# A change to a kernel

A Trainium2 kernel in raw Bass. Each change is traced through the code before it is run; then its result is given, and at the end why.

## The inputs

The reference program's inputs, by name, type and shape:

~~~text
x: float32 [50000, 128]
src: int32 [25000]
dst: int32 [25000]
edge_attr_32: float32 [25000, 32]
node_vec: float32 [50000]
L0_gnn_mW1: float32 [290, 128]
L0_gnn_mb1: float32 [128]
L0_gnn_mW2: float32 [128, 128]
L0_gnn_mb2: float32 [128]
L0_gnn_uW1: float32 [257, 128]
L0_gnn_ub1: float32 [128]
L0_gnn_uW2: float32 [128, 128]
L0_gnn_ub2: float32 [128]
L0_gnn_ln_gamma: float32 [128]
L0_gnn_ln_beta: float32 [128]
~~~

## The kernel

This version passes the check below.

~~~python
from contextlib import ExitStack
import concourse.bass as bass
from concourse import mybir
P = 128
H = 128
EDGE_DIM = 32
NODES = 50000
EDGES = 25000
EPS = 1e-5
E_TILES = 4
E_STEP = E_TILES * P
EDGE_STEPS = -(-EDGES // E_STEP)
EDGES_PAD = EDGE_STEPS * E_STEP
N_TILES = 8
N_STEP = N_TILES * P
NODE_STEPS = -(-NODES // N_STEP)
NODES_PAD = NODE_STEPS * N_STEP
DUMMY = NODES_PAD
TABLE_ROWS = NODES_PAD + P
ROW = 1 + H
FEAT = 1 + EDGE_DIM + 1
SRC_ROW = 1 + EDGE_DIM + ROW
RING = 4
NEAR = 1024
EDGES_AHEAD, X_AHEAD = 3, 4
PIECES = 2
SCATTER_LAG = 5
NODE_LAG = 6
X_ON_VECTOR = 3
X_TILES_AT = (4, 6, 8)[:X_ON_VECTOR]
X_EARLY = 2
N_PARTS = 9 * N_TILES
PART_GROUPS = 1 + -(-NODE_STEPS // N_TILES)
MAGIC = 0x5F3759DF
C_IDENT, C_LOWER, C_DUMMY, C_PLACE = 0, P, 2 * P, 2 * P + 1
EDGE_COLS = EDGES_PAD // P
C_COLS = C_PLACE + EDGE_COLS
WHOLE, EDGES_ONLY, NODES_ONLY = "whole", "edges", "nodes"
def wait(eng, semaphore, count):
    if isinstance(count, int) and count <= 0:
        return
    eng.wait_ge(semaphore, count)
def wait_apart(eng, semaphore, count, passed):
    if isinstance(count, int) and count <= 0:
        return
    eng.wait_ge(semaphore, count)
    eng.sem_inc(passed, 1)
class Step:
    def __init__(self, n, phase, quarter):
        self.n = n
        self.slot = phase % RING
        self.fills4 = quarter + phase // RING
        self.half = phase % 2
        self.fills2 = 2 * quarter + phase // 2
class Iteration:
    def __init__(self, mode, phase, quarter):
        self.mode = mode
        self.phase, self.quarter = phase, quarter
        self.n = RING * quarter + phase
        self.edges, self.nodes = mode != NODES_ONLY, mode != EDGES_ONLY
        self.lag = NODE_LAG if mode == WHOLE else 2
    def _step(self, shift, steps, present):
        n = self.n + shift
        if not present or (isinstance(n, int) and not 0 <= n < steps):
            return None
        return Step(n, self.phase + shift, self.quarter)
    def edge(self, shift):
        return self._step(shift, EDGE_STEPS, self.edges)
    def node(self, shift):
        return self._step(shift - self.lag, NODE_STEPS, self.nodes)
    def clearing(self, shift):
        return self._step(shift, NODE_STEPS, self.edges)
    def edges_upto(self, shift):
        if not self.edges:
            return EDGE_STEPS
        n = self.n + shift + 1
        return min(max(n, 0), EDGE_STEPS) if isinstance(n, int) else n
    def nodes_upto(self, shift):
        if not self.nodes:
            return 0
        n = self.n - self.lag + shift + 1
        return min(max(n, 0), NODE_STEPS) if isinstance(n, int) else n
    def stats_before(self):
        return self.n + (EDGE_STEPS if self.mode == NODES_ONLY else 0)
PIPELINES = {WHOLE: (NODE_LAG + 4, EDGE_STEPS - 2, NODE_STEPS + NODE_LAG + 3),
             EDGES_ONLY: (SCATTER_LAG + 4, EDGE_STEPS - 2, EDGE_STEPS + SCATTER_LAG),
             NODES_ONLY: (8, NODE_STEPS - 1, NODE_STEPS + 5)}
def run_pipeline(eng, mode, body):
    first, last, total = PIPELINES[mode]
    first = -(-first // RING)
    last = last // RING
    for n in range(first * RING):
        body(Iteration(mode, n % RING, n // RING))
    with eng.Fori(first, last) as quarter:
        for phase in range(RING):
            body(Iteration(mode, phase, quarter))
    for n in range(last * RING, total):
        body(Iteration(mode, n % RING, n // RING))
def gnn_layer(nc, rows, ends, dst_place, attr, node_vec, mW1, mb1, mW2, mb2, uW1, ub1, uW2, ub2,
              gamma, beta, consts, out):
    f32, bf16, i32 = mybir.dt.float32, mybir.dt.bfloat16, mybir.dt.int32
    ALU, ACT, AX = mybir.AluOpType, mybir.ActivationFunctionType, mybir.AxisListType
    ends_v = ends.rearrange("(s p t) c -> s p (t c)", p=P, t=E_TILES)
    dst_v = dst_place.rearrange("(s n) -> s n", n=E_STEP)
    attr_v = attr.rearrange("(s p t) f -> s p t f", p=P, t=E_TILES)
    rows_v = rows.rearrange("(s p j) f -> s p j f", p=P, j=N_TILES)
    out_v = out.rearrange("(s p j) f -> s p j f", p=P, j=N_TILES)
    table = nc.dram_tensor("table", (TABLE_ROWS, H), f32, kind="Internal").ap()
    table_v = table[0:NODES_PAD, :].rearrange("(s p j) f -> s p j f", p=P, j=N_TILES)
    ctx = ExitStack()
    with ctx:
        def sb(name, shape, dt=f32):
            return ctx.enter_context(nc.sbuf_tensor(name, shape, dt))
        def pb(name, shape, dt=f32):
            return ctx.enter_context(nc.psum_tensor(name, shape, dt))
        def sem(name):
            return ctx.enter_context(nc.semaphore(name))
        const = sb("const_sb", [P, C_COLS])
        ident, lower = const[:, C_IDENT:C_IDENT + P], const[:, C_LOWER:C_LOWER + P]
        dummy_row, place = const[:, C_DUMMY:C_DUMMY + 1], const[:, C_PLACE:C_PLACE + EDGE_COLS]
        ident_b = sb("ident_b", [P, P], bf16)
        w_src, w_dst, w_feat = sb("w_src", [P, H]), sb("w_dst", [P, H]), sb("w_feat", [FEAT, H])
        w_node, w_agg, w_msg, w_msg_t = sb("w_node", [P, H]), sb("w_agg", [P, H]), sb("w_msg", [P, H]), sb("w_msg_t", [P, H])
        w_fold, w_out = sb("w_fold", [P, H]), sb("w_out", [P, H])
        mb1_col, ub1_col, mb2_col, w_coord_col = (sb(n, [P, 1]) for n in ("mb1_col", "ub1_col", "mb2_col", "w_coord_col"))
        gamma_b, beta_b = sb("gamma_b", [P, 1, H]), sb("beta_b", [P, 1, H])
        bias_rest = sb("bias_rest", [1, 2, 3, H])
        bias_part = sb("bias_part", [1, 2, 3, H], bf16)
        bias_rows = sb("bias_rows", [96, 2, H], bf16)
        ones_rows = sb("ones_rows", [96, P], bf16)
        coord = sb("coord", [P, NODE_STEPS, N_TILES])
        coord_rest = sb("coord_rest", [P, NODE_STEPS, N_TILES])
        coord_part = sb("coord_part", [P, NODE_STEPS, N_TILES, 3, 3], bf16)
        wc_part = sb("wc_part", [P, 3], bf16)
        wc_rest = sb("wc_rest", [P, 3])
        wc_cols = sb("wc_cols", [P, N_TILES, N_TILES, 3, 3], bf16)
        wc_rows = sb("wc_rows", [N_PARTS, N_TILES, H], bf16)
        coord_t = sb("coord_t", [N_PARTS, NODE_STEPS, P], bf16)
        zeros = sb("zeros", [P, N_TILES, H])
        dst_all = sb("dst_all", [P, EDGE_COLS], i32)
        off_place, off_square = sb("off_place", [P, EDGE_COLS]), sb("off_square", [P, EDGE_COLS])
        off_most, off_max, near = sb("off_most", [P, 1]), sb("off_max", [1, 1]), sb("near", [1, 1], i32)
        end_idx = [sb(f"end_idx{b}", [P, E_TILES, 2], i32) for b in range(RING)]
        dst_row = [sb(f"dst_row{b}", [P, E_STEP], i32) for b in range(RING)]
        src_in = [sb(f"src_in{b}", [P, E_TILES, SRC_ROW]) for b in range(RING)]
        dst_in = [sb(f"dst_in{b}", [P, E_TILES, ROW]) for b in range(RING)]
        ends_norm = [sb(f"ends_norm{b}", [P, 2 * E_TILES, H]) for b in range(2)]
        ends_t, feat_t = sb("ends_t", [P, 2 * E_STEP]), sb("feat_t", [FEAT, E_STEP])
        hidden_e, msg, sums = sb("hidden_e", [P, E_STEP]), sb("msg", [P, E_STEP]), [sb(f"sums{b}", [P, E_TILES, H]) for b in range(RING)]
        equal = [sb(f"equal{b}", [P, E_TILES, P]) for b in range(RING)]
        upto, own_off = sb("upto", [P, E_TILES]), sb("own_off", [P, E_TILES])
        row_off = sb("row_off", [P, E_TILES])
        table_row = [sb(f"table_row{b}", [P, E_TILES], i32) for b in range(RING)]
        x_in = [sb(f"x_in{b}", [P, N_TILES, ROW]) for b in range(RING)]
        agg_in = [sb(f"agg_in{b}", [P, N_TILES, H]) for b in range(2)]
        x_norm = [sb(f"x_norm{b}", [P, N_TILES, H]) for b in range(2)]
        x_beta = [sb(f"x_beta{b}", [P, N_TILES, H]) for b in range(2)]
        h_t = [sb(f"h_t{b}", [P, N_STEP]) for b in range(2)]
        hidden_n = sb("hidden_n", [P, N_STEP])
        y_norm = [sb(f"y_norm{b}", [P, N_TILES, H]) for b in range(2)]
        scaled = sb("scaled", [P, N_TILES, H])
        y_out = [sb(f"y_out{b}", [P, N_TILES, H]) for b in range(2)]
        NS = 3 * N_TILES
        stats = sb("stats", [P, NS, 6])
        s_add, s_sub, s_m2, s_m2s, s_sq, var = (
            sb(n, [P, NS]) for n in ("s_add", "s_sub", "s_m2", "s_m2s", "s_sq", "var"))
        guess, halley, root_a, root_b, root_c, root_d, newton_a, newton_b = (
            sb(n, [P, NS]) for n in ("guess", "halley", "root_a", "root_b", "root_c", "root_d", "newton_a", "newton_b"))
        rstd = [sb(f"rstd{b}", [P, NS]) for b in range(RING)]
        minus = [sb(f"minus{b}", [P, NS]) for b in range(RING)]
        ps_t = pb("ps_t", [P, N_STEP])
        ps_hid = pb("ps_hid", [P, N_STEP])
        ps_upd = pb("ps_upd", [P, N_STEP])
        ps_e = pb("ps_e", [P, E_STEP])
        ps_f = pb("ps_f", [P, E_STEP])
        sp_passed, pool_passed = sem("sp_passed"), sem("pool_passed")
        consts_loaded, weights_loaded = sem("consts_loaded"), sem("weights_loaded")
        zeros_made, dummies_cleared = sem("zeros_made"), sem("dummies_cleared")
        cleared = [sem(f"cleared{b}") for b in range(RING)]
        near_known = sem("near_known")
        off_most_ready, off_row_ready = sem("off_most_ready"), sem("off_row_ready")
        weights_multiplied, weights_copied = sem("weights_multiplied"), sem("weights_copied")
        setup_ops, setup_ready, bias_spread = sem("setup_ops"), sem("setup_ready"), sem("bias_spread")
        parts_ready, parts_transposed, parts_copied = sem("parts_ready"), sem("parts_transposed"), sem("parts_copied")
        edge_loaded = [sem(f"edge_loaded{b}") for b in range(RING)]
        gathered = [sem(f"gathered{b}") for b in range(RING)]
        x_loaded = [sem(f"x_loaded{b}") for b in range(RING)]
        agg_loaded = [sem(f"agg_loaded{b}") for b in range(2)]
        stored = [sem(f"stored{b}") for b in range(2)]
        feat_joined, ends_norm_ready = sem("feat_joined"), sem("ends_norm_ready")
        ends_transposed, ends_copied = sem("ends_transposed"), sem("ends_copied")
        hidden_e_summed, hidden_e_ready = sem("hidden_e_summed"), sem("hidden_e_ready")
        msg_summed, msg_ready = sem("msg_summed"), sem("msg_ready")
        equal_ready, rows_ready, row_ops = sem("equal_ready"), sem("rows_ready"), sem("row_ops")
        sums_summed, sums_ready = sem("sums_summed"), sem("sums_ready")
        scattered = sem("scattered")
        x_beta_ready, x_norm_ready, x_norm_rest_ready = sem("x_beta_ready"), sem("x_norm_ready"), sem("x_norm_rest_ready")
        x_transposed, x_copied = sem("x_transposed"), sem("x_copied")
        hidden_n_summed, hidden_n_ready = sem("hidden_n_summed"), sem("hidden_n_ready")
        update_summed, y_norm_ready = sem("update_summed"), sem("y_norm_ready")
        scaled_ready, out_ready = sem("scaled_ready"), sem("out_ready")
        stat_ops, rstd_ready = sem("stat_ops"), sem("rstd_ready")
        block = ctx.enter_context(nc.Block())
        def near_flag(eng):
            eng.wait_ge(near_known, 1)
            return eng.value_load(near[0:1, 0:1], min_val=0, max_val=1)
        N_WEIGHTS = 16
        @block.sync
        def _(sp):
            sp.dma_start(dst_all[:, :], dst_place.rearrange("(p j) -> p j", p=P)).then_inc(consts_loaded, 16)
            sp.dma_start(const[:, :], consts).then_inc(consts_loaded, 16)
            def transfer(dst, source, done):
                each = N_TILES // PIECES
                for piece in range(PIECES):
                    part = slice(piece * each, (piece + 1) * each)
                    sp.dma_start(dst[:, part, :], source[:, part, :]).then_inc(done, 16)
            def load_edges(s):
                b = s.slot
                wait_apart(sp, gathered[b], s.fills4 * 32 * E_TILES, sp_passed)
                wait_apart(sp, rows_ready, s.n - RING + 1, sp_passed)
                wait_apart(sp, ends_transposed, s.n - RING + 1, sp_passed)
                sp.dma_start(end_idx[b][:, :, :].rearrange("p t c -> p (t c)"), ends_v[s.n]).then_inc(edge_loaded[b], 16)
                sp.dma_start(dst_row[b][:, :], dst_v[bass.ds(s.n, 1), :].broadcast_to([P, E_STEP])).then_inc(edge_loaded[b], 16)
                sp.dma_start(src_in[b][:, :, 1:1 + EDGE_DIM], attr_v[s.n]).then_inc(edge_loaded[b], 16)
            def load_nodes(k):
                b = k.slot
                wait_apart(sp, x_norm_ready, k.n - RING + 1, sp_passed)
                wait_apart(sp, x_norm_rest_ready, k.n - RING + 1, sp_passed)
                wait_apart(sp, x_beta_ready, k.n - RING + 1, sp_passed)
                transfer(x_in[b], rows_v[k.n], x_loaded[b])
            def clear(block):
                wait_apart(sp, cleared[block.slot], 16 * PIECES * block.fills4, sp_passed)
                transfer(table_v[block.n], zeros, cleared[block.slot])
            def body(it):
                if it.mode == EDGES_ONLY and isinstance(it.n, int) and it.n == 0:
                    with sp.Fori(0, NODE_STEPS // RING) as quarter:
                        for phase in range(RING):
                            clear(Step(RING * quarter + phase, phase, quarter))
                    for n in range(NODE_STEPS // RING * RING, NODE_STEPS):
                        clear(Step(n, n % RING, n // RING))
                if it.mode == WHOLE and (block := it.clearing(0)):
                    clear(block)
                if k := it.node(0):
                    b = k.half
                    reach = k.n + 2 if it.mode == WHOLE else EDGE_STEPS
                    wait_apart(sp, scattered, 16 * E_TILES * (min(reach, EDGE_STEPS) if isinstance(reach, int) else reach), sp_passed)
                    wait_apart(sp, hidden_n_summed, k.n - 1, sp_passed)
                    transfer(agg_in[b], table_v[k.n], agg_loaded[b])
                if k := it.node(-3):
                    b = k.half
                    wait_apart(sp, out_ready, k.n + 1, sp_passed)
                    transfer(out_v[k.n], y_out[b], stored[b])
                if (k := it.node(3)) and not (isinstance(k.n, int) and k.n < X_AHEAD):
                    load_nodes(k)
                if (s := it.edge(2)) and not (isinstance(s.n, int) and s.n < EDGES_AHEAD):
                    load_edges(s)
            for n in range(EDGES_AHEAD):
                load_edges(Step(n, n, 0))
            sp.wait_ge(zeros_made, 1)
            sp.dma_start(table[DUMMY:TABLE_ROWS, :], zeros[:, 0, :]).then_inc(dummies_cleared, 16)
            for n in range(X_AHEAD):
                load_nodes(Step(n, n, 0))
            flag = near_flag(sp)
            with sp.If(flag > 0):
                run_pipeline(sp, WHOLE, body)
            with sp.Else():
                run_pipeline(sp, EDGES_ONLY, body)
                run_pipeline(sp, NODES_ONLY, body)
            for b in range(2):
                sp.wait_ge(stored[b], 16 * PIECES * ((NODE_STEPS + 1 - b) // 2))
        @block.gpsimd
        def _(pool):
            nc.gpsimd.memset(zeros[:, :, :], 0.0).then_inc(zeros_made, 1)
            def gather(s, t, side, dst):
                nc.gpsimd.indirect_dma_start(
                    out=dst, out_offset=None, in_=rows,
                    in_offset=bass.IndirectOffsetOnAxis(ap=end_idx[s.slot][:, t, side:side + 1], axis=0),
                ).then_inc(gathered[s.slot], 16)
            def body(it):
                new, old = it.edge(0), it.edge(-SCATTER_LAG)
                if new:
                    wait_apart(pool, edge_loaded[new.slot], (new.fills4 + 1) * 48, pool_passed)
                    wait_apart(pool, ends_norm_ready, new.n - RING + 1, pool_passed)
                    wait_apart(pool, ends_transposed, new.n - RING + 1, pool_passed)
                for t in range(E_TILES):
                    if old:
                        if t == 0:
                            wait_apart(pool, sums_ready, old.n + 1, pool_passed)
                            wait_apart(pool, rows_ready, old.n + 1, pool_passed)
                            if isinstance(old.n, int) and old.n == 0:
                                pool.wait_ge(dummies_cleared, 16)
                            if it.mode == WHOLE:
                                if near_clear := it.clearing(1 - SCATTER_LAG):
                                    wait_apart(pool, cleared[near_clear.slot], 16 * PIECES * (near_clear.fills4 + 1), pool_passed)
                                if isinstance(old.n, int) and old.n == 0:
                                    pool.wait_ge(cleared[0], 16 * PIECES)
                            elif isinstance(old.n, int) and old.n == 0:
                                for b in range(RING):
                                    pool.wait_ge(cleared[b], 16 * PIECES * len(range(b, NODE_STEPS, RING)))
                        wait_apart(pool, scattered, 16 * (E_TILES * old.n + t), pool_passed)
                        nc.gpsimd.indirect_dma_start(
                            out=table, out_offset=bass.IndirectOffsetOnAxis(ap=table_row[old.slot][:, t:t + 1], axis=0),
                            in_=sums[old.slot][:, t, :], in_offset=None, compute_op=ALU.add,
                        ).then_inc(scattered, 16)
                    if new:
                        gather(new, t, 0, src_in[new.slot][:, t, 1 + EDGE_DIM:SRC_ROW])
                        gather(new, t, 1, dst_in[new.slot][:, t, :])
            flag = near_flag(pool)
            with pool.If(flag > 0):
                run_pipeline(pool, WHOLE, body)
            with pool.Else():
                run_pipeline(pool, EDGES_ONLY, body)
            pool.wait_ge(scattered, 16 * E_TILES * EDGE_STEPS)
        @block.tensor
        def _(pe):
            def cols(t):
                return slice(t * P, (t + 1) * P)
            pe.wait_ge(consts_loaded, 32)
            pe.wait_ge(off_most_ready, 1)
            nc.tensor.transpose(ps_f[0:1, 0:P], off_most[:, :], ident).then_inc(off_row_ready, 1)
            pe.wait_ge(weights_loaded, 16 * N_WEIGHTS)
            nc.tensor.transpose(ps_e[:, 0:P], w_msg[:, :], ident).then_inc(weights_multiplied, 1)
            pe.wait_ge(weights_copied, 1)
            nc.tensor.matmul(ps_hid[:, 0:P], w_msg_t[:, :], w_agg[:, :], start=True, stop=True)
            nc.tensor.matmul(ps_upd[0:1, 0:P], mb2_col[:, :], w_agg[:, :], start=True, stop=True).then_inc(weights_multiplied, 1)
            pe.wait_ge(parts_ready, 1)
            for g in range(PART_GROUPS):
                if g >= 2:
                    pe.wait_ge(parts_copied, g - 1)
                bank = (ps_t[0:N_PARTS, 0:E_STEP] if g % 2 == 0 else ps_t[0:N_PARTS, E_STEP:N_STEP]).bitcast(bf16)
                for j in range(N_TILES):
                    if g == 0:
                        last = nc.tensor.transpose(bank[:, cols(j)], wc_cols[:, j, :, :, :].rearrange("p j a w -> p (j a w)"), ident_b[:, :])
                    elif (k := (g - 1) * N_TILES + j) < NODE_STEPS:
                        last = nc.tensor.transpose(bank[:, cols(j)], coord_part[:, k, :, :, :].rearrange("p j a w -> p (j a w)"), ident_b[:, :])
                last.then_inc(parts_transposed, 1)
            pe.wait_ge(parts_copied, PART_GROUPS)
            pe.wait_ge(setup_ready, 1)
            pe.wait_ge(bias_spread, 1)
            def body(it):
                nxt, k, own, e, old = it.node(1), it.node(0), it.edge(-1), it.edge(-2), it.edge(-3)
                if k:
                    pe.wait_ge(x_copied, k.n + 1)
                    wait(pe, hidden_n_ready, k.n)
                    pe.wait_ge(agg_loaded[k.half], 16 * PIECES * (k.fills2 + 1))
                    for j in range(N_TILES):
                        if j % E_TILES == 0:
                            bank = slice(j * P, j * P + E_STEP)
                            nc.tensor.matmul(ps_hid[:, bank], w_node[:, :], h_t[k.half][:, bank], start=True, stop=False)
                        nc.tensor.matmul(ps_hid[:, cols(j)], wc_rows[:, j, :], coord_t[:, k.n, :], start=False, stop=False)
                        last = nc.tensor.matmul(ps_hid[:, cols(j)], agg_in[k.half][:, j, :], ident, is_transpose=True,
                                                start=False, stop=j % E_TILES == E_TILES - 1)
                    last.then_inc(hidden_n_summed, 1)
                if old:
                    pe.wait_ge(msg_ready, old.n + 1)
                    pe.wait_ge(equal_ready, old.n + 1)
                    wait(pe, ends_copied, it.edges_upto(-2))
                    for t in range(E_TILES):
                        last = nc.tensor.matmul(ps_f[:, cols(t)], equal[old.slot][:, t, :], msg[:, cols(t)], start=True, stop=True)
                    last.then_inc(sums_summed, 1)
                if e:
                    pe.wait_ge(ends_copied, e.n + 1)
                    wait(pe, msg_ready, e.n)
                    nc.tensor.matmul(ps_e[:, :], w_src[:, :], ends_t[:, 0:E_STEP], start=True, stop=False)
                    nc.tensor.matmul(ps_e[:, :], w_dst[:, :], ends_t[:, E_STEP:], start=False, stop=False)
                    nc.tensor.matmul(ps_e[:, :], w_feat[:, :], feat_t[:, :], start=False, stop=True).then_inc(hidden_e_summed, 1)
                if nxt:
                    pe.wait_ge(x_norm_ready, nxt.n + 1)
                    pe.wait_ge(x_norm_rest_ready, nxt.n + 1)
                    wait(pe, x_copied, nxt.n)
                    wait(pe, ends_copied, it.edges_upto(-2))
                    for j in range(N_TILES):
                        last = nc.tensor.transpose(ps_t[:, cols(j)], x_norm[nxt.half][:, j, :], ident)
                    last.then_inc(x_transposed, 1)
                if k:
                    pe.wait_ge(hidden_n_ready, k.n + 1)
                    for j in range(N_TILES):
                        if j % E_TILES == 0:
                            wait(pe, y_norm_ready, 2 * k.n - 1 + j // E_TILES)
                        nc.tensor.matmul(ps_upd[:, cols(j)], ones_rows[:, :], bias_rows[:, 1, :], start=True, stop=False)
                        nc.tensor.matmul(ps_upd[:, cols(j)], hidden_n[:, cols(j)], w_out[:, :], start=False, stop=False)
                        last = nc.tensor.matmul(ps_upd[:, cols(j)], h_t[k.half][:, cols(j)], ident, is_transpose=True, start=False, stop=True)
                        if j % E_TILES == E_TILES - 1:
                            last.then_inc(update_summed, 1)
                if e:
                    pe.wait_ge(hidden_e_ready, e.n + 1)
                    for t in range(E_TILES):
                        nc.tensor.matmul(ps_e[:, cols(t)], ones_rows[:, :], bias_rows[:, 0, :], start=True, stop=False)
                        last = nc.tensor.matmul(ps_e[:, cols(t)], hidden_e[:, cols(t)], w_fold[:, :], start=False, stop=True)
                    last.then_inc(msg_summed, 1)
                if own:
                    pe.wait_ge(ends_norm_ready, own.n + 1)
                    wait(pe, ends_copied, own.n)
                    wait(pe, x_copied, it.nodes_upto(1))
                    for t in range(2 * E_TILES):
                        nc.tensor.transpose(ps_t[:, cols(t)], ends_norm[own.half][:, t, :], ident)
                    pe.wait_ge(edge_loaded[own.slot], (own.fills4 + 1) * 48)
                    pe.wait_ge(gathered[own.slot], (own.fills4 + 1) * 32 * E_TILES)
                    pe.wait_ge(feat_joined, own.n + 1)
                    wait(pe, sums_ready, it.edges_upto(-3))
                    for t in range(E_TILES):
                        last = nc.tensor.transpose(ps_f[:, cols(t)], src_in[own.slot][:, t, 0:P], ident)
                    last.then_inc(ends_transposed, 1)
            flag = near_flag(pe)
            with pe.If(flag > 0):
                run_pipeline(pe, WHOLE, body)
            with pe.Else():
                run_pipeline(pe, EDGES_ONLY, body)
                run_pipeline(pe, NODES_ONLY, body)
        @block.scalar
        def _(act):
            loads = (
                (w_src[:, :], mW1[0:H, :]), (w_dst[:, :], mW1[H:2 * H, :]),
                (w_feat[0:1, :], mW1[2 * H + EDGE_DIM + 1:2 * H + EDGE_DIM + 2, :]),
                (w_feat[1:1 + EDGE_DIM + 1, :], mW1[2 * H:2 * H + EDGE_DIM + 1, :]),
                (w_node[:, :], uW1[0:H, :]), (w_agg[:, :], uW1[H:2 * H, :]), (w_msg[:, :], mW2),
                (w_out[:, :], uW2), (mb1_col[:, :], mb1.rearrange("(p o) -> p o", o=1)),
                (ub1_col[:, :], ub1.rearrange("(p o) -> p o", o=1)),
                (mb2_col[:, :], mb2.rearrange("(p o) -> p o", o=1)),
                (w_coord_col[:, :], uW1[2 * H:2 * H + 1, :].rearrange("o n -> n o")),
                (bias_rest[0:1, 1, 0, :], ub2.rearrange("(o n) -> o n", o=1)),
                (gamma_b[:, 0, :], gamma.rearrange("(o n) -> o n", o=1).broadcast_to([P, H])),
                (beta_b[:, 0, :], beta.rearrange("(o n) -> o n", o=1).broadcast_to([P, H])),
                (coord[:, :, :], node_vec.rearrange("(s p j) -> p s j", p=P, j=N_TILES)))
            assert len(loads) == N_WEIGHTS
            for dst, source in loads:
                act.dma_start(dst, source).then_inc(weights_loaded, 16)
            act.wait_ge(weights_multiplied, 1)
            nc.scalar.activation(w_msg_t[:, :], ps_e[:, 0:P], ACT.Copy).then_inc(weights_copied, 1)
            act.wait_ge(weights_multiplied, 2)
            nc.scalar.activation(w_fold[:, :], ps_hid[:, 0:P], ACT.Copy)
            nc.scalar.activation(bias_rest[0:1, 0, 0, :], ps_upd[0:1, 0:P], ACT.Copy).then_inc(weights_copied, 1)
            for g in range(PART_GROUPS):
                act.wait_ge(parts_transposed, g + 1)
                bank = (ps_t[0:N_PARTS, 0:E_STEP] if g % 2 == 0 else ps_t[0:N_PARTS, E_STEP:N_STEP]).bitcast(bf16)
                if g == 0:
                    dst, n = wc_rows[:, :, :], N_TILES
                else:
                    n = min(N_TILES, NODE_STEPS - (g - 1) * N_TILES)
                    dst = coord_t[:, (g - 1) * N_TILES:(g - 1) * N_TILES + n, :]
                nc.scalar.activation(dst.rearrange("q j p -> q (j p)"), bank[:, 0:n * P], ACT.Copy).then_inc(parts_copied, 1)
            act.wait_ge(setup_ready, 1)
            for w in range(3):
                last = nc.scalar.activation(bias_rows[32 * w:32 * w + 1, :, :], bias_part[0:1, :, w, :], ACT.Copy)
            last.then_inc(bias_spread, 1)
            def body(it):
                nxt, near_nxt, k, prev = it.node(2), it.node(1), it.node(0), it.node(-1)
                own, e, old = it.edge(-1), it.edge(-2), it.edge(-3)
                now, was = it.phase, (it.phase - 1) % RING
                def norm(dst, source, c, slot):
                    return nc.scalar.activation(dst, source, ACT.Identity, bias=minus[slot][:, c:c + 1], scale=rstd[slot][:, c:c + 1])
                if own:
                    act.wait_ge(rstd_ready, it.stats_before())
                    act.wait_ge(gathered[own.slot], (own.fills4 + 1) * 32 * E_TILES)
                    wait(act, ends_transposed, own.n - 1)
                    for t in range(E_TILES):
                        norm(ends_norm[own.half][:, E_TILES + t, :], dst_in[own.slot][:, t, 1:], E_TILES + t, was)
                if old:
                    act.wait_ge(msg_summed, old.n + 1)
                    wait(act, sums_summed, old.n)
                    nc.scalar.activation(msg[:, :], ps_e[:, :], ACT.Copy).then_inc(msg_ready, 1)
                if e:
                    act.wait_ge(ends_transposed, e.n + 1)
                    wait(act, hidden_e_summed, e.n)
                    nc.scalar.activation(ends_t[:, :], ps_t[:, :], ACT.Relu)
                    nc.scalar.activation(feat_t[:, :], ps_f[0:FEAT, :], ACT.Copy).then_inc(ends_copied, 1)
                if near_nxt:
                    act.wait_ge(rstd_ready, it.stats_before())
                    act.wait_ge(x_loaded[near_nxt.slot], 16 * PIECES * (near_nxt.fills4 + 1))
                    for j in range(X_EARLY, N_TILES - X_ON_VECTOR):
                        last = norm(x_norm[near_nxt.half][:, j, :], x_in[near_nxt.slot][:, j, 1:], 2 * E_TILES + j, was)
                    last.then_inc(x_norm_ready, 1)
                if k:
                    act.wait_ge(hidden_n_summed, k.n + 1)
                    wait(act, update_summed, 2 * k.n)
                    nc.scalar.activation(hidden_n[:, :], ps_hid[:, :], ACT.Silu, bias=ub1_col[:, :]).then_inc(hidden_n_ready, 1)
                if old:
                    act.wait_ge(sums_summed, old.n + 1)
                    wait(act, scattered, 16 * E_TILES * (old.n - RING + 1))
                    nc.scalar.activation(sums[old.slot][:, :, :].rearrange("p t f -> p (t f)"), ps_f[:, :], ACT.Copy).then_inc(sums_ready, 1)
                if prev:
                    act.wait_ge(rstd_ready, it.stats_before() + 1)
                    act.wait_ge(update_summed, 2 * prev.n + 2)
                    wait(act, scaled_ready, prev.n - 1)
                    for j in range(N_TILES):
                        last = norm(y_norm[prev.half][:, j, :], ps_upd[:, j * P:(j + 1) * P], 2 * E_TILES + N_TILES + j, now)
                        if j % E_TILES == E_TILES - 1:
                            last.then_inc(y_norm_ready, 1)
                if near_nxt:
                    act.wait_ge(x_transposed, near_nxt.n + 1)
                    wait(act, update_summed, 2 * near_nxt.n - 2)
                    nc.scalar.activation(h_t[near_nxt.half][:, :], ps_t[:, :], ACT.Relu).then_inc(x_copied, 1)
                if e:
                    act.wait_ge(hidden_e_summed, e.n + 1)
                    wait(act, msg_summed, e.n)
                    nc.scalar.activation(hidden_e[:, :], ps_e[:, :], ACT.Silu, bias=mb1_col[:, :]).then_inc(hidden_e_ready, 1)
                if own:
                    for t in range(E_TILES):
                        last = norm(ends_norm[own.half][:, t, :], src_in[own.slot][:, t, FEAT:], t, was)
                    last.then_inc(ends_norm_ready, 1)
                if nxt:
                    act.wait_ge(rstd_ready, it.stats_before() + 1)
                    act.wait_ge(x_loaded[nxt.slot], 16 * PIECES * (nxt.fills4 + 1))
                    wait(act, x_transposed, nxt.n - 1)
                    for j in range(X_EARLY):
                        norm(x_norm[nxt.half][:, j, :], x_in[nxt.slot][:, j, 1:], 2 * E_TILES + j, now)
            flag = near_flag(act)
            with act.If(flag > 0):
                run_pipeline(act, WHOLE, body)
            with act.Else():
                run_pipeline(act, EDGES_ONLY, body)
                run_pipeline(act, NODES_ONLY, body)
        STAT_OPS = 13
        @block.vector
        def _(dve):
            V = nc.vector
            dve.wait_ge(consts_loaded, 32)
            V.tensor_tensor(off_place[:, :], dst_all[:, :], place, ALU.subtract).then_inc(setup_ops, 1)
            dve.wait_ge(setup_ops, 1)
            V.tensor_tensor(off_square[:, :], off_place[:, :], off_place[:, :], ALU.mult).then_inc(setup_ops, 1)
            dve.wait_ge(setup_ops, 2)
            V.tensor_reduce(off_most[:, :], off_square[:, :], AX.X, ALU.max).then_inc(off_most_ready, 1)
            V.tensor_copy(ident_b[:, :], ident)
            V.memset(bias_rows[:, :, :], 0.0)
            V.memset(ones_rows[:, :], 1.0)
            V.memset(wc_cols[:, :, :, :, :], 0.0).then_inc(setup_ops, 1)
            dve.wait_ge(off_row_ready, 1)
            V.tensor_reduce(off_max[:, :], ps_f[0:1, 0:P], AX.X, ALU.max).then_inc(setup_ops, 1)
            dve.wait_ge(setup_ops, 4)
            V.tensor_scalar(near[:, :], off_max[:, :], float(NEAR) ** 2, None, ALU.is_le).then_inc(near_known, 1)
            dve.wait_ge(weights_loaded, 16 * N_WEIGHTS)
            done = 4
            for part in range(3):
                c_from, w_from = (coord, w_coord_col[:, :]) if part == 0 else (coord_rest, wc_rest[:, part - 1:part])
                V.tensor_copy(wc_part[:, part:part + 1], w_from)
                V.tensor_copy(coord_part[:, :, :, part, :],
                              c_from[:, :, :].rearrange("p s (j o) -> p (s j) o", o=1).broadcast_to([P, NODE_STEPS * N_TILES, 3])
                              .rearrange("p (s j) w -> p s j w", j=N_TILES)).then_inc(setup_ops, 1)
                done += 1
                dve.wait_ge(setup_ops, done)
                if part < 2:
                    V.tensor_tensor(wc_rest[:, part:part + 1], w_from, wc_part[:, part:part + 1], ALU.subtract)
                    V.tensor_tensor(coord_rest[:, :, :], c_from[:, :, :], coord_part[:, :, :, part, 0], ALU.subtract).then_inc(setup_ops, 1)
                    done += 1
                    dve.wait_ge(setup_ops, done)
            for j in range(N_TILES):
                last = V.tensor_copy(wc_cols[:, j, j, :, :], wc_part[:, :].rearrange("p (o w) -> p o w", o=1).broadcast_to([P, 3, 3]))
            last.then_inc(parts_ready, 1)
            dve.wait_ge(weights_copied, 2)
            for part in range(3):
                V.tensor_copy(bias_part[:, :, part, :], bias_rest[:, :, part, :]).then_inc(setup_ops if part < 2 else setup_ready, 1)
                if part < 2:
                    done += 1
                    dve.wait_ge(setup_ops, done)
                    V.tensor_tensor(bias_rest[:, :, part + 1, :], bias_rest[:, :, part, :], bias_part[:, :, part, :],
                                    ALU.subtract).then_inc(setup_ops, 1)
                    done += 1
                    dve.wait_ge(setup_ops, done)
            def body(it):
                new, nxt, prev = it.edge(0), it.node(2), it.node(-1)
                own, near_nxt, done = it.edge(-1), it.node(1), it.node(-2)
                b, was = it.phase, (it.phase - 1) % RING
                HALF = N_TILES // 2
                def beside(n):
                    if own and n < E_TILES:
                        if n == 0:
                            dve.wait_ge(edge_loaded[own.slot], (own.fills4 + 1) * 48)
                            wait(dve, sums_summed, own.n - RING + 1)
                        last = V.scalar_tensor_tensor(
                            equal[own.slot][:, n, :], dst_row[own.slot][:, :].rearrange("p (j t) -> p t j", t=E_TILES)[:, n, :],
                            end_idx[own.slot][:, n, 1:2], lower, ALU.is_equal, ALU.mult, accum_out=upto[:, n:n + 1])
                        if n == E_TILES - 1:
                            last.then_inc(equal_ready, 1)
                            V.tensor_scalar(own_off[:, :], end_idx[own.slot][:, :, 1], dummy_row, None, ALU.subtract).then_inc(row_ops, 1)
                    if own and n == E_TILES + 1:
                        dve.wait_ge(row_ops, 2 * own.n + 1)
                        V.scalar_tensor_tensor(row_off[:, :], upto[:, :], 1.5, own_off[:, :], ALU.is_lt, ALU.mult).then_inc(row_ops, 1)
                    if own and n == E_TILES + 5:
                        dve.wait_ge(row_ops, 2 * own.n + 2)
                        wait(dve, scattered, 16 * E_TILES * (own.n - RING + 1))
                        V.tensor_scalar(table_row[own.slot][:, :], row_off[:, :], dummy_row, None, ALU.add).then_inc(rows_ready, 1)
                    if done and n in (12, 13):
                        part = slice(0, HALF) if n == 12 else slice(HALF, N_TILES)
                        dve.wait_ge(y_norm_ready, 2 * done.n + 2)
                        last = V.tensor_tensor(scaled[:, part, :], y_norm[done.half][:, part, :],
                                               gamma_b[:, :, :].broadcast_to([P, HALF, H]), ALU.mult)
                        if n == 13:
                            last.then_inc(scaled_ready, 1)
                    if done and n in (14, 15):
                        part = slice(0, HALF) if n == 14 else slice(HALF, N_TILES)
                        dve.wait_ge(scaled_ready, done.n + 1)
                        dve.wait_ge(x_beta_ready, done.n + 1)
                        wait(dve, stored[done.half], 16 * PIECES * done.fills2)
                        last = V.tensor_tensor(y_out[done.half][:, part, :], scaled[:, part, :], x_beta[done.half][:, part, :], ALU.add)
                        if n == 15:
                            last.then_inc(out_ready, 1)
                    if near_nxt and n in X_TILES_AT:
                        j = N_TILES - X_ON_VECTOR + X_TILES_AT.index(n)
                        c = 2 * E_TILES + j
                        if n == X_TILES_AT[0]:
                            dve.wait_ge(rstd_ready, it.stats_before())
                            wait(dve, x_transposed, near_nxt.n - 1)
                        last = V.tensor_scalar(x_norm[near_nxt.half][:, j, :], x_in[near_nxt.slot][:, j, 1:],
                                               rstd[was][:, c:c + 1], minus[was][:, c:c + 1], ALU.mult, ALU.add)
                        if n == X_TILES_AT[-1]:
                            last.then_inc(x_norm_rest_ready, 1)
                    if prev and n in (16, 17):
                        part = slice(0, HALF) if n == 16 else slice(HALF, N_TILES)
                        wait(dve, out_ready, prev.n - 1)
                        last = V.tensor_tensor(x_beta[prev.half][:, part, :], x_in[prev.slot][:, part, 1:],
                                               beta_b[:, :, :].broadcast_to([P, HALF, H]), ALU.add)
                        if n == 17:
                            last.then_inc(x_beta_ready, 1)
                if not (new or nxt or prev):
                    for n in (16, 17, 12, 13, 14, 15, *range(12)):
                        beside(n)
                    return
                base = it.stats_before() * STAT_OPS
                lo = 0 if new else 2 * E_TILES if nxt else 2 * E_TILES + N_TILES
                hi = 2 * E_TILES + 2 * N_TILES if prev else 2 * E_TILES + N_TILES if nxt else 2 * E_TILES
                at = slice(lo, hi)
                for n in (16, 17):
                    beside(n)
                if nxt:
                    dve.wait_ge(x_loaded[nxt.slot], 16 * PIECES * (nxt.fills4 + 1))
                    for j in range(N_TILES):
                        last = V.bn_stats(stats[:, 2 * E_TILES + j, :], x_in[nxt.slot][:, j, 1:])
                if new:
                    dve.wait_ge(gathered[new.slot], (new.fills4 + 1) * 32 * E_TILES)
                    V.tensor_copy(src_in[new.slot][:, :, 0:1], dst_in[new.slot][:, :, 0:1]).then_inc(feat_joined, 1)
                    for t in range(E_TILES):
                        V.bn_stats(stats[:, t, :], src_in[new.slot][:, t, FEAT:])
                        last = V.bn_stats(stats[:, E_TILES + t, :], dst_in[new.slot][:, t, 1:])
                for n in (12, 13, 14, 15):
                    beside(n)
                if prev:
                    for j in range(N_TILES):
                        if j % E_TILES == 0:
                            dve.wait_ge(update_summed, 2 * prev.n + 1 + j // E_TILES)
                        last = V.bn_stats(stats[:, 2 * E_TILES + N_TILES + j, :], ps_upd[:, j * P:(j + 1) * P])
                last.then_inc(stat_ops, 1)
                beside(0)
                dve.wait_ge(stat_ops, base + 1)
                V.tensor_tensor(s_sub[:, at], stats[:, at, 1], stats[:, at, 4], ALU.subtract)
                V.tensor_tensor(s_m2[:, at], stats[:, at, 2], stats[:, at, 5], ALU.add)
                V.tensor_tensor(s_add[:, at], stats[:, at, 1], stats[:, at, 4], ALU.add).then_inc(stat_ops, 1)
                beside(1)
                dve.wait_ge(stat_ops, base + 2)
                V.scalar_tensor_tensor(s_sq[:, at], s_sub[:, at], 0.25, s_sub[:, at], ALU.mult, ALU.mult)
                V.tensor_scalar(s_m2s[:, at], s_m2[:, at], 1.0 / H, EPS, ALU.mult, ALU.add).then_inc(stat_ops, 1)
                beside(2)
                dve.wait_ge(stat_ops, base + 3)
                V.tensor_tensor(var[:, at], s_m2s[:, at], s_sq[:, at], ALU.add).then_inc(stat_ops, 1)
                beside(3)
                dve.wait_ge(stat_ops, base + 4)
                V.tensor_scalar(guess[:, at].bitcast(i32), var[:, at].bitcast(i32), -0.5, MAGIC, ALU.mult, ALU.add).then_inc(stat_ops, 1)
                beside(4)
                dve.wait_ge(stat_ops, base + 5)
                V.tensor_tensor(root_a[:, at], guess[:, at], guess[:, at], ALU.mult).then_inc(stat_ops, 1)
                beside(5)
                dve.wait_ge(stat_ops, base + 6)
                V.tensor_tensor(root_b[:, at], root_a[:, at], var[:, at], ALU.mult).then_inc(stat_ops, 1)
                beside(6)
                dve.wait_ge(stat_ops, base + 7)
                V.tensor_scalar(root_c[:, at], root_b[:, at], 0.375, -1.25, ALU.mult, ALU.add).then_inc(stat_ops, 1)
                beside(7)
                dve.wait_ge(stat_ops, base + 8)
                V.tensor_tensor(root_d[:, at], root_c[:, at], root_b[:, at], ALU.mult).then_inc(stat_ops, 1)
                beside(8)
                dve.wait_ge(stat_ops, base + 9)
                V.scalar_tensor_tensor(halley[:, at], root_d[:, at], 1.875, guess[:, at], ALU.add, ALU.mult).then_inc(stat_ops, 1)
                beside(9)
                dve.wait_ge(stat_ops, base + 10)
                V.tensor_tensor(newton_a[:, at], halley[:, at], halley[:, at], ALU.mult).then_inc(stat_ops, 1)
                beside(10)
                dve.wait_ge(stat_ops, base + 11)
                V.scalar_tensor_tensor(newton_b[:, at], newton_a[:, at], -0.5, var[:, at], ALU.mult, ALU.mult).then_inc(stat_ops, 1)
                beside(11)
                dve.wait_ge(stat_ops, base + 12)
                wait(dve, ends_norm_ready, it.edges_upto(-RING))
                wait(dve, x_norm_ready, it.nodes_upto(-2))
                V.scalar_tensor_tensor(rstd[b][:, at], newton_b[:, at], 1.5, halley[:, at], ALU.add, ALU.mult).then_inc(stat_ops, 1)
                dve.wait_ge(stat_ops, base + STAT_OPS)
                V.scalar_tensor_tensor(minus[b][:, at], s_add[:, at], -0.5, rstd[b][:, at], ALU.mult, ALU.mult).then_inc(rstd_ready, 1)
            flag = near_flag(dve)
            with dve.If(flag > 0):
                run_pipeline(dve, WHOLE, body)
            with dve.Else():
                run_pipeline(dve, EDGES_ONLY, body)
                run_pipeline(dve, NODES_ONLY, body)
def kernel(x, src, dst, edge_attr_32, node_vec, L0_gnn_mW1, L0_gnn_mb1, L0_gnn_mW2, L0_gnn_mb2, L0_gnn_uW1,
           L0_gnn_ub1, L0_gnn_uW2, L0_gnn_ub2, L0_gnn_ln_gamma, L0_gnn_ln_beta):
    import numpy as np
    import concourse.bacc as bacc
    from concourse.bass_utils import run_bass_kernel_spmd
    x, node_vec, src, dst, attr = (np.asarray(a) for a in (x, node_vec, src, dst, edge_attr_32))
    vec = np.zeros(NODES_PAD, node_vec.dtype)
    vec[:NODES] = node_vec
    rows = np.zeros((NODES_PAD, ROW), x.dtype)
    rows[:NODES, 1:] = x
    rows[:NODES, 0] = node_vec
    ends = np.full((EDGES_PAD, 2), NODES, src.dtype)
    ends[:EDGES, 0] = src
    ends[:EDGES, 1] = dst
    dst_place = np.full(EDGES_PAD, NODES, dst.dtype)
    dst_place[:EDGES] = dst
    attr_pad = np.zeros((EDGES_PAD, EDGE_DIM), attr.dtype)
    attr_pad[:EDGES] = attr
    consts = np.zeros((P, C_COLS), np.float32)
    consts[:, C_IDENT:C_IDENT + P] = np.eye(P)
    consts[:, C_LOWER:C_LOWER + P] = np.tri(P)
    consts[:, C_DUMMY] = DUMMY + np.arange(P)
    consts[:, C_PLACE:] = (np.arange(EDGES_PAD) * (NODES // EDGES)).reshape(P, EDGE_COLS)
    arrays = {"rows": rows, "ends": ends, "dst": dst_place, "attr": attr_pad, "node_vec": vec,
              "mW1": L0_gnn_mW1, "mb1": L0_gnn_mb1, "mW2": L0_gnn_mW2, "mb2": L0_gnn_mb2,
              "uW1": L0_gnn_uW1, "ub1": L0_gnn_ub1, "uW2": L0_gnn_uW2, "ub2": L0_gnn_ub2,
              "gamma": L0_gnn_ln_gamma, "beta": L0_gnn_ln_beta, "consts": consts}
    nc = bacc.Bacc("TRN2", target_bir_lowering=False, num_devices=1)
    arrays = {f"in_{n}": np.ascontiguousarray(a) for n, a in arrays.items()}
    args = [nc.dram_tensor(n, a.shape, mybir.dt.from_np(a.dtype), kind="ExternalInput").ap() for n, a in arrays.items()]
    out = nc.dram_tensor("out", (NODES_PAD, H), mybir.dt.float32, kind="ExternalOutput").ap()
    gnn_layer(nc, *args, out)
    result = run_bass_kernel_spmd(nc, [arrays], core_ids=[0])
    return result.results[0]["out"][:NODES]
~~~

## The check

Each version is built for the chip and then run in the instruction-level simulator with its race detector on. The run must end, and the outputs must be finite and agree with the reference within bounds. A version can fail by a data race, a semaphore race, a deadlock, NaN or inf, wrong values, a read of memory that it has not written, or a refusal by the build. The simulator fills memory that was never written with NaN and refuses most reads of bytes that still belong to an earlier tile.

## Change 1, to the kernel above

~~~diff
--- before.py
+++ after.py
@@ -22,7 +22,7 @@
 SRC_ROW = 1 + EDGE_DIM + ROW
 RING = 4
 NEAR = 1024
-EDGES_AHEAD, X_AHEAD = 3, 4
+EDGES_AHEAD, X_AHEAD = 3, 3
 PIECES = 2
 SCATTER_LAG = 5
 NODE_LAG = 6
@@ -174,7 +174,8 @@
         ps_e = pb("ps_e", [P, E_STEP])
         ps_f = pb("ps_f", [P, E_STEP])
         sp_passed, pool_passed = sem("sp_passed"), sem("pool_passed")
-        consts_loaded, weights_loaded = sem("consts_loaded"), sem("weights_loaded")
+        consts_loaded, fold_loaded = sem("consts_loaded"), sem("fold_loaded")
+        weights_loaded, late_loaded = sem("weights_loaded"), sem("late_loaded")
         zeros_made, dummies_cleared = sem("zeros_made"), sem("dummies_cleared")
         cleared = [sem(f"cleared{b}") for b in range(RING)]
         near_known = sem("near_known")
@@ -204,7 +205,7 @@
         def near_flag(eng):
             eng.wait_ge(near_known, 1)
             return eng.value_load(near[0:1, 0:1], min_val=0, max_val=1)
-        N_WEIGHTS = 16
+        N_FOLD, N_WEIGHTS, N_LATE = 4, 8, 4
         @block.sync
         def _(sp):
             sp.dma_start(dst_all[:, :], dst_place.rearrange("(p j) -> p j", p=P)).then_inc(consts_loaded, 16)
@@ -271,6 +272,12 @@
         @block.gpsimd
         def _(pool):
             nc.gpsimd.memset(zeros[:, :, :], 0.0).then_inc(zeros_made, 1)
+            for dst, source in (
+                    (coord[:, :, :], node_vec.rearrange("(s p j) -> p s j", p=P, j=N_TILES)),
+                    (w_coord_col[:, :], uW1[2 * H:2 * H + 1, :].rearrange("o n -> n o")),
+                    (gamma_b[:, 0, :], gamma.rearrange("(o n) -> o n", o=1).broadcast_to([P, H])),
+                    (beta_b[:, 0, :], beta.rearrange("(o n) -> o n", o=1).broadcast_to([P, H]))):
+                pool.dma_start(dst, source).then_inc(late_loaded, 16)
             def gather(s, t, side, dst):
                 nc.gpsimd.indirect_dma_start(
                     out=dst, out_offset=None, in_=rows,
@@ -318,7 +325,7 @@
             pe.wait_ge(consts_loaded, 32)
             pe.wait_ge(off_most_ready, 1)
             nc.tensor.transpose(ps_f[0:1, 0:P], off_most[:, :], ident).then_inc(off_row_ready, 1)
-            pe.wait_ge(weights_loaded, 16 * N_WEIGHTS)
+            pe.wait_ge(fold_loaded, 16 * N_FOLD)
             nc.tensor.transpose(ps_e[:, 0:P], w_msg[:, :], ident).then_inc(weights_multiplied, 1)
             pe.wait_ge(weights_copied, 1)
             nc.tensor.matmul(ps_hid[:, 0:P], w_msg_t[:, :], w_agg[:, :], start=True, stop=True)
@@ -327,7 +334,7 @@
             for g in range(PART_GROUPS):
                 if g >= 2:
                     pe.wait_ge(parts_copied, g - 1)
-                bank = (ps_t[0:N_PARTS, 0:E_STEP] if g % 2 == 0 else ps_t[0:N_PARTS, E_STEP:N_STEP]).bitcast(bf16)
+                bank = (ps_hid[0:N_PARTS, 0:E_STEP] if g % 2 == 0 else ps_hid[0:N_PARTS, E_STEP:N_STEP]).bitcast(bf16)
                 for j in range(N_TILES):
                     if g == 0:
                         last = nc.tensor.transpose(bank[:, cols(j)], wc_cols[:, j, :, :, :].rearrange("p j a w -> p (j a w)"), ident_b[:, :])
@@ -335,6 +342,7 @@
                         last = nc.tensor.transpose(bank[:, cols(j)], coord_part[:, k, :, :, :].rearrange("p j a w -> p (j a w)"), ident_b[:, :])
                 last.then_inc(parts_transposed, 1)
             pe.wait_ge(parts_copied, PART_GROUPS)
+            pe.wait_ge(weights_loaded, 16 * N_WEIGHTS)
             pe.wait_ge(setup_ready, 1)
             pe.wait_ge(bias_spread, 1)
             def body(it):
@@ -409,21 +417,18 @@
                 run_pipeline(pe, NODES_ONLY, body)
         @block.scalar
         def _(act):
-            loads = (
-                (w_src[:, :], mW1[0:H, :]), (w_dst[:, :], mW1[H:2 * H, :]),
-                (w_feat[0:1, :], mW1[2 * H + EDGE_DIM + 1:2 * H + EDGE_DIM + 2, :]),
-                (w_feat[1:1 + EDGE_DIM + 1, :], mW1[2 * H:2 * H + EDGE_DIM + 1, :]),
-                (w_node[:, :], uW1[0:H, :]), (w_agg[:, :], uW1[H:2 * H, :]), (w_msg[:, :], mW2),
-                (w_out[:, :], uW2), (mb1_col[:, :], mb1.rearrange("(p o) -> p o", o=1)),
-                (ub1_col[:, :], ub1.rearrange("(p o) -> p o", o=1)),
-                (mb2_col[:, :], mb2.rearrange("(p o) -> p o", o=1)),
-                (w_coord_col[:, :], uW1[2 * H:2 * H + 1, :].rearrange("o n -> n o")),
-                (bias_rest[0:1, 1, 0, :], ub2.rearrange("(o n) -> o n", o=1)),
-                (gamma_b[:, 0, :], gamma.rearrange("(o n) -> o n", o=1).broadcast_to([P, H])),
-                (beta_b[:, 0, :], beta.rearrange("(o n) -> o n", o=1).broadcast_to([P, H])),
-                (coord[:, :, :], node_vec.rearrange("(s p j) -> p s j", p=P, j=N_TILES)))
-            assert len(loads) == N_WEIGHTS
-            for dst, source in loads:
+            for dst, source in (
+                    (w_msg[:, :], mW2), (w_agg[:, :], uW1[H:2 * H, :]),
+                    (mb2_col[:, :], mb2.rearrange("(p o) -> p o", o=1)),
+                    (bias_rest[0:1, 1, 0, :], ub2.rearrange("(o n) -> o n", o=1))):
+                act.dma_start(dst, source).then_inc(fold_loaded, 16)
+            for dst, source in (
+                    (w_src[:, :], mW1[0:H, :]), (w_dst[:, :], mW1[H:2 * H, :]),
+                    (w_feat[0:1, :], mW1[2 * H + EDGE_DIM + 1:2 * H + EDGE_DIM + 2, :]),
+                    (w_feat[1:1 + EDGE_DIM + 1, :], mW1[2 * H:2 * H + EDGE_DIM + 1, :]),
+                    (mb1_col[:, :], mb1.rearrange("(p o) -> p o", o=1)),
+                    (w_node[:, :], uW1[0:H, :]), (w_out[:, :], uW2),
+                    (ub1_col[:, :], ub1.rearrange("(p o) -> p o", o=1))):
                 act.dma_start(dst, source).then_inc(weights_loaded, 16)
             act.wait_ge(weights_multiplied, 1)
             nc.scalar.activation(w_msg_t[:, :], ps_e[:, 0:P], ACT.Copy).then_inc(weights_copied, 1)
@@ -432,7 +437,7 @@
             nc.scalar.activation(bias_rest[0:1, 0, 0, :], ps_upd[0:1, 0:P], ACT.Copy).then_inc(weights_copied, 1)
             for g in range(PART_GROUPS):
                 act.wait_ge(parts_transposed, g + 1)
-                bank = (ps_t[0:N_PARTS, 0:E_STEP] if g % 2 == 0 else ps_t[0:N_PARTS, E_STEP:N_STEP]).bitcast(bf16)
+                bank = (ps_hid[0:N_PARTS, 0:E_STEP] if g % 2 == 0 else ps_hid[0:N_PARTS, E_STEP:N_STEP]).bitcast(bf16)
                 if g == 0:
                     dst, n = wc_rows[:, :, :], N_TILES
                 else:
@@ -528,7 +533,7 @@
             V.tensor_reduce(off_max[:, :], ps_f[0:1, 0:P], AX.X, ALU.max).then_inc(setup_ops, 1)
             dve.wait_ge(setup_ops, 4)
             V.tensor_scalar(near[:, :], off_max[:, :], float(NEAR) ** 2, None, ALU.is_le).then_inc(near_known, 1)
-            dve.wait_ge(weights_loaded, 16 * N_WEIGHTS)
+            dve.wait_ge(late_loaded, 16 * N_LATE)
             done = 4
             for part in range(3):
                 c_from, w_from = (coord, w_coord_col[:, :]) if part == 0 else (coord_rest, wc_rest[:, part - 1:part])
~~~

### Trace

1. The diff, in order:
- `X_AHEAD` goes 4 to 3: the preload count of `x_in` slots and the skip test before `load_nodes`.
- Semaphores `fold_loaded` and `late_loaded` are added; the counts become `N_FOLD, N_WEIGHTS, N_LATE = 4, 8, 4`.
- gpsimd issues four DMAs: `coord`, `w_coord_col`, `gamma_b`, `beta_b`, on `late_loaded`.
- The tensor queue waits `fold_loaded` 64 before the `w_msg` transpose.
- Part transposes target `ps_hid` halves instead of `ps_t` halves.
- A tensor wait on `weights_loaded` 128 is placed after the part groups.
- The scalar queue issues 4 fold loads and 8 weight loads.
- The scalar part copies read `ps_hid`.
- The vector wait becomes `late_loaded` 64.

2. `X_AHEAD`. Preload covers k = 0, 1, 2 in slots 0 to 2. In WHOLE mode `it.node(3)` gives k = n - 3, so k = 3 is loaded at n = 6 and k = 4 at n = 7. The first reader of k = 3 is `nxt = it.node(2)`, k = n - 4, at n = 7, with `x_loaded[3]` >= 32. Could SP be stuck at n = 6 first? It waits `scattered` >= 64 * 2 = 128, which needs scatters of edge steps 0 and 1, issued by gpsimd at n = 5 and 6. These need `sums_ready` 2, produced by ScalarE at n = 4, and `rows_ready` 2, produced by VectorE at n = 2. None needs x tile 3. In NODES_ONLY, k = n + 1, so k = 3 loads at n = 2 and is read at n = 3; its SP predecessor at n = 2 is `agg_in` for k = 0, waiting on scatters already complete from the edge pipeline. The last loads use the same formula as before. No slot is skipped or filled twice, so the increment totals on `x_loaded` stay as they were.

3. Load counts. The fold list has four entries: `w_msg`, `w_agg`, `mb2_col`, `bias_rest[.,1,0]`. The weights list has eight: `w_src`, `w_dst`, two parts of `w_feat`, `mb1_col`, `w_node`, `w_out`, `ub1_col`. The late list has four. That is 16 in all, the same set as the old tuple. Each wait asks for the full total (64, 128, 64), so no partial count can satisfy it, which is the condition the Trainium skill gives for "DMA: Bandwidth & Descriptors".

4. Readers of the moved loads.
- `w_msg`, `w_agg`, `mb2_col`: TensorE after `fold_loaded` 64.
- `bias_rest` for ub2: VectorE after `weights_copied` 2, which follows `weights_multiplied`, which follows the fold wait.
- `w_src`, `w_dst`, `w_feat`, `w_node`, `w_out`: the TensorE body, after `weights_loaded` 128.
- `mb1_col`, `ub1_col`: ScalarE reads them only after `hidden_e_summed` or `hidden_n_summed`, produced by TensorE matmuls past that wait.
- `coord`, `w_coord_col`, `gamma_b`, `beta_b`: VectorE only, after `late_loaded` 64.
Every one has an ordering chain.

5. Are the new gpsimd DMAs legal? They are plain fp32 HBM to SBUF copies with no transpose flag. `coord` has 128 * 49 = 6272 runs of 32 bytes, about 392 per engine, far under anything resembling a ring limit. Their destinations have no other writer. `zeros` is untouched by them.

6. Part transposes into `ps_hid`. `ps_hid` is [128, 1024] fp32, four KiB per partition, two banks. Group 0 uses `ps_hid[0:N_PARTS, 0:E_STEP]` bitcast to bf16, giving 1024 bf16 columns in bank 0, rows 0 to 71. Group 1 uses bank 1, group 2 bank 0 again. Group g >= 2 waits `parts_copied` g - 1, so group 2 follows the copy of group 0, and group 7 (last, since PART_GROUPS = 1 + 7 = 8) waits 6, the copy of group 5 from its bank. Within the groups the two-bank rotation holds. The body's first write to `ps_hid` comes after `parts_copied` 8.

7. What lived in `ps_hid` before group 0? TensorE does `nc.tensor.matmul(ps_hid[:, 0:P], w_msg_t, w_agg, ...)`, then the `ps_upd` matmul with `.then_inc(weights_multiplied, 1)`, value 2. ScalarE waits for 2 and runs `nc.scalar.activation(w_fold[:, :], ps_hid[:, 0:P], ACT.Copy)`, then the `bias_rest` copy incrementing `weights_copied` to 2. Does TensorE wait for that read before overwriting? Its only wait on `weights_copied` asks for 1, before the matmul, and that count comes from the `w_msg_t` copy. Next it has `pe.wait_ge(parts_ready, 1)`, then for g = 0 no wait at all, since `if g >= 2` is false.

8. Could `parts_ready` carry the order? It is incremented by the last `wc_cols` copy on VectorE. Before that VectorE waits `consts_loaded`, `off_row_ready`, its own `setup_ops` and `late_loaded`. `dve.wait_ge(weights_copied, 2)` stands after `last.then_inc(parts_ready, 1)`. So no chain runs from ScalarE's `w_fold` read to `parts_ready`. The later `parts_transposed` wait orders ScalarE after TensorE, not the reverse.

9. Overlap in bytes: the `w_fold` read covers partitions 0 to 127, bytes 0 to 511 of bank 0. Group 0, j = 0, writes bf16 columns 0 to 127, bytes 0 to 255, and j = 1 writes bytes 256 to 511, on partitions 0 to 71. These are the same bytes. The Trainium skill, "PSUM — Partial Sum Buffer", also makes a TensorE write against a ScalarE read in one bank and quadrant a collision. Before the change group 0 wrote `ps_t`, which no earlier setup step used, so the missing wait was harmless. The fold loads and the late loads now run on separate semaphores, so either side may arrive first. If the transposes win, `w_fold` receives transposed parts.

10. Remaining places: `ps_t` now has its first writer in the body. `ps_e` and `ps_f` setup uses keep their chains: `weights_copied` 1 for `ps_e`, `near_known` for `ps_f`.

11. Weighing: loads, counts and preload close. The unordered pair is ScalarE's read of `ps_hid[:, 0:P]` into `w_fold` and TensorE's group 0 transposes into that bank. It is missing on every run as an ordering, though slow `coord` work may separate the two in time. Wrong values would be its consequence on an unlucky schedule; a race detector should report the pair first.

Verdict before the run: it fails with a data race (chance of passing: 12 in 100).

### Result

The version failed with a data race.

~~~text
PsumBankConflict: PSUM bank conflict (core 0): PE WRITE(ps_hid) and the earlier Activation READ(ps_hid) both use PSUM bank 2, partitions 0-31, and nothing orders them: the earlier instruction is Activation instruction #14 and engine PE is only synchronized with Activation instructions through #13.
Prior Instruction I-7961 : ACT Activation wait:S[weights_multiplied]>=2 out=[dt.float32@w_fold_set:[[128, 128], [1, 128]]] in=[dt.float32@ps_hid_set:[[1024, 128], [1, 128]], 0, 1, 0] func=ActivationFunctionType.Copy 
Current Instruction I-3993 :  PE Matmult wait:S[parts_ready]>=1 out=[dt.bfloat16@ps_hid_set:[[2048, 72], [1, 128]]] in=[dt.bfloat16@ident_b_set:[[128, 128], [1, 128]], dt.bfloat16@wc_cols_set:[[576, 128], [1, 72]]] start_tensor_calc=True stop_tensor_calc=True is_transpose=True tile_size=(128, 128) tile_position=(0, 0) 
~~~

## Trying a fix

Step 7 found this. The message's I-7961 is the `w_fold` copy, Activation #14, and I-3993 is the first `wc_cols` transpose; PE is synchronized only through #13, the `w_msg_t` copy. A repair has to make TensorE wait for `weights_copied` 2 before group 0.

~~~diff
--- before.py
+++ after.py
@@ -331,4 +331,5 @@
             nc.tensor.matmul(ps_hid[:, 0:P], w_msg_t[:, :], w_agg[:, :], start=True, stop=True)
             nc.tensor.matmul(ps_upd[0:1, 0:P], mb2_col[:, :], w_agg[:, :], start=True, stop=True).then_inc(weights_multiplied, 1)
+            pe.wait_ge(weights_copied, 2)
             pe.wait_ge(parts_ready, 1)
             for g in range(PART_GROUPS):
~~~

ScalarE raises `weights_copied` to 2 on the `bias_rest` copy, which follows the `w_fold` copy in its queue, so both reads precede group 0. No cycle arises: that copy needs only `weights_multiplied` 2, issued earlier by TensorE. The second increment comes after TensorE's wait for 1, so the counts stay ordered. Remaining doubt lies in places the first fault hid: the gpsimd loads and the later fill of `x_in` slot 3, whose waits trace cleanly. Chance of passing: 92 in 100.

The patched version passed the check.

The run confirms that a wait for `weights_copied` 2 ahead of group 0 is enough for the check; the patched version was not run on a chip. This cures the fault and keeps the whole change, `ps_hid` scratch included. The count also covers the `bias_rest` copy, which reads `ps_upd`, so the transposes give up their overlap with that copy as well. A wait for 2 is not the only possible repair: an increment on the `w_fold` copy, on a semaphore of its own that TensorE waits for before group 0, would order the pair too; that was not run.

## Why change 1 failed

The rule that decides the case is that two engines on one PSUM bank and quadrant must be ordered; it stands in the message and in the Trainium skill, "PSUM — Partial Sum Buffer". Until the change the groups wrote `ps_t`, which no earlier setup step touched, so a count of 1 was enough. By that page an overlap on a chip raises an error and mostly corrupts the read; a late read would also take transposed parts as `w_fold`.

The trace in hindsight. The forecast before the first run was right, and steps 7 and 8 decided it. Step 9 matched the bytes, and the bf16 output on 72 partitions agrees with it. The message numbers banks over all of PSUM, while the trace numbered them inside `ps_hid`. The patched version keeps the split loads, the gpsimd DMAs and `X_AHEAD` 3, which supports steps 2 to 5 in the simulator for the branch of `flag` that was taken, though no run tested those hunks alone. One clause of step 2 is wrong: in NODES_ONLY the scatters need not be complete when SP reaches n = 2, since SP waits for no `scattered` count in EDGES_ONLY. Its conclusion holds, because those scatters belong to the edge pipeline and need no x tile. Whether the transposes can really overtake the read, left open in step 11, was not settled by a run.

To carry over. When scratch use moves to another PSUM buffer, list the earlier accesses by other engines, reads and writes, to the same banks and quadrants. Check that each is ordered before the first new write, by a wait on the writer's queue or by a chain of waits through other engines, and that the count covers the last of them, not one before it.
